# A change to a kernel

A Trainium2 kernel in Tile. Each change is traced through the code before it is run; then its result is given, and at the end why.

## The kernel

This version passes the check below. Parts that the changes do not touch are left out, as marked.

~~~python
from contextlib import ExitStack, contextmanager
import concourse.bass as bass
import concourse.tile as tile
from concourse import mybir
from concourse.masks import make_identity
from concourse._compat import with_exitstack
F32 = mybir.dt.float32
BF16 = mybir.dt.bfloat16
I32 = mybir.dt.int32
U8 = mybir.dt.uint8
F8 = mybir.dt.float8e4
F32R = mybir.dt.float32r
# ... lines 13 to 16 left out
def binary(
# ... lines 18 to 22 left out
    adj_t: bass.AP,
# ... lines 24 to 36 left out
):
    nc = tc.nc
    P = 128
    N, D = x.shape
    assert D == P
    T = -(-N // P)
    TF = N // P
    NPAD = T * P
# ... lines 45 to 48 left out
    BLK = list(zip(CUTS[:-1], CUTS[1:]))
    E0 = [(c, min(c + 512, N)) for c in range(0, N, 512)]
    TILES = [range(c // P, min(c // P + 4, T)) for c, _ in E0]
    NB = len(E0)
    CUT = 3 * 512
    NLAST = 4
    def rows(t):
        return min(P, N - t * P)
    def cols(t):
        return slice(t * P, (t + 1) * P)
    def vcols(t):
        return slice(t * P, t * P + rows(t))
    def tiles_of(b):
        return slice(TILES[b][0], TILES[b][-1] + 1)
    def spans(b):
        lo = E0[b][0]
        return slice(lo, lo + len(TILES[b]) * P)
    nc.scalar.preload_act_table_set("natural_log_exp_and_others")
    dram = ctx.enter_context(tc.tile_pool(name="dram", bufs=1, space=bass.MemoryType.DRAM))
    const = ctx.enter_context(tc.tile_pool(name="const", bufs=1))
    big = ctx.enter_context(tc.tile_pool(name="big", bufs=1))
# ... lines 70 to 92 left out
    def load(name, shape, src, queue):
        t = const.tile(shape, F32, name=name)
        queue.dma_start(t, src)
        return t
    def vectors(name, vs, queue):
        row = const.tile([len(vs), P], F32, name=name + "_r")
        for i, v in enumerate(vs):
            queue.dma_start(row[i : i + 1, :], v.rearrange("(o p) -> o p", o=1))
# ... lines 101 to 123 left out
    row_b = big.tile([P, NPAD], F32, name="row_b")
# ... lines 125 to 133 left out
    def layernorm(b, dst, factor=None):
# ... lines 135 to 142 left out
        for q, t in enumerate(TILES[b]):
# ... lines 144 to 162 left out
    odd = const.tile([P, T], F32, name="odd")
    nc.gpsimd.memset(odd, 0.0)
# ... lines 165 to 172 left out
    def fill(src, t):
        a = stream.tile([P, N], F32, tag="a", name="a")
        if rows(t) < P:
            nc.gpsimd.memset(a, 0.0)
        nc.sync.dma_start(a[: rows(t), :], src[t * P : t * P + rows(t), :])
        return a
    def convert(t, a):
        return nc.scalar.activation(adjt8[: rows(t), t, :], a[: rows(t), :], AF.Sign, saturate=False)
# ... lines 181 to 183 left out
    AFTER = {4 + 2 * i: t for i, t in enumerate(EARLY)}
    SUMMED = [t for t in range(T - 2) if t % 2 == 0]
    @contextmanager
    def in_order():
# ... lines 188 to 192 left out
        for k, ins in enumerate(traced):
# ... lines 194 to 204 left out
    with ExitStack() as s0:
# ... lines 206 to 217 left out
        ahead_a = {t: fill(adj_t, t) for t in FIRST_T}
        for b in range(NB):
# ... lines 220 to 228 left out
            nc.scalar.activation(row_b[:, spans(b)], p[:, :w], AF.Exp, scale=0.8)
            for half in range(0, len(TILES[b]), 2):
                p = acc_bank(2 + done % 2)
                done += 1
                ts = slice(TILES[b][half], TILES[b][half] + 2)
                pv = p[:, : 2 * (P + 2)].rearrange("p (t w) -> p t w", w=P + 2)
                for q in range(2):
                    nc.tensor.matmul(pv[:, q, :], hT[:, cols(half + q)], w0_ext, start=True, stop=True)
# ... lines 237 to 247 left out
        accs = [acc_bank(b) for b in range(NB)]
# ... lines 249 to 269 left out
        for t in range(T):
            a = fill(adj, t)
            taus[t] = []
            for h, (h0, h1) in enumerate(((0, CUT), (CUT, N))):
                tau = edge.tile([P, h1 - h0], F32, tag=f"tau{h}", name=f"tau{h}")
                taus[t].append(tau)
                nc.vector.scalar_tensor_tensor(
                    tau, row_b[:, h0:h1], sg[:, t : t + 1], a[:, h0:h1], ALU.max, ALU.mult
                )
                if t == SUMMED[0]:
                    nc.vector.tensor_scalar_mul(acc_d[:, h0:h1], tau, es[:, t : t + 1])
                elif t in SUMMED:
                    nc.vector.scalar_tensor_tensor(
                        acc_d[:, h0:h1], tau, es[:, t : t + 1], acc_d[:, h0:h1], ALU.mult, ALU.add
                    )
                if t < T - 2:
                    for b in range(3 * h, 3 * h + 3):
                        numerators(hw[:, t, :], taus[t], b, t == 0, False)
                if t not in SUMMED:
                    den_sums(esw[:, t], tau, h, t == T - 1 and h == 1)
                if t == SUMMED[-1] + 1:
                    den_sums(one_hot, acc_d, h)
            a8 = l0.tile([P, N], F8, tag="a8", name="a8", bufs=2)
            tc.keep_in_program_order(
                nc.scalar.activation(a8, a, AF.Sign, accum_out=deg[:, t : t + 1], saturate=False)
            )
            nc.gpsimd.dma_start(adj8_d[cols(t), :], a8)
            if t in AFTER:
                u = AFTER[t]
                convert(u, fill(adj_t, u))
            if t == 6:
                w1_sb = load("w1_sb", [P, P], w1, nc.sync)
                wn_sb = load("wn_sb", [P, P], w_n, nc.sync)
                wc_sb = load("wc_sb", [P, P], w_c, nc.sync)
                w3_sb = load("w3_sb", [P, P], w3, nc.sync)
            if t == 8:
                a3s = vectors("a3s", (a3[0, :P], a3[0, P:]), nc.sync)
                vecs = vectors("vecs", (b_n, b_c, gamma, beta), nc.sync)
            if t == 10:
                wn_t = transposed("wn_t", wn_sb)
                wc_t = transposed("wc_t", wc_sb)
                w3_ext = with_scores("w3_ext", w3_sb, transposed("w3_t", w3_sb), a3s)
    streaming.close()
# ... lines 313 to 320 stand in the diff
    def halves(hi, lo, src, b):
        ts = tiles_of(b)
        n = len(TILES[b])
        nc.vector.tensor_copy(hi[:, ts, :], src[:, :n, :])
        nc.vector.tensor_sub(lo[:, ts, :], src[:, :n, :], hi[:, ts, :].bitcast(F32))
    def ln_stats(b):
        ts = tiles_of(b)
        for t in TILES[b]:
            nc.vector.bn_stats(st[:, t, :], xs[:, t, :])
        for t in TILES[b]:
            nc.vector.bn_aggr(mv[:, t, :], st[:, t, :])
        inv_sqrt(rstd[:, ts], mv[:, ts, 1], 1e-5)
    def ln_scale(b, factor=None):
        ts = tiles_of(b)
        if factor is not None:
            nc.vector.tensor_mul(rstd[:, ts], rstd[:, ts], factor[:, ts])
        nc.vector.scalar_tensor_tensor(shift[:, ts], mv[:, ts, 0], -1.0, rstd[:, ts], ALU.mult, ALU.mult)
    def ln_apply(b, dst):
        for q, t in enumerate(TILES[b]):
            nc.scalar.activation(
                dst[:, q, :], xs[:, t, :], AF.Relu, bias=shift[:, t : t + 1], scale=rstd[:, t : t + 1]
            )
    def rounded(src, lo, hi, eng):
        m = cast.tile([P, 2048], F32R, tag="m", name="m")
        if eng is nc.scalar:
            nc.scalar.copy(m[:, : hi - lo], src[:, lo:hi])
        else:
            nc.vector.tensor_copy(m[:, : hi - lo], src[:, lo:hi])
        return m
    def to_row(b, acc, eng):
        lo, hi = E0[b]
        (nc.scalar.copy if eng is nc.scalar else nc.vector.tensor_copy)(row_b[:, lo:hi], acc[:, : hi - lo])
    PASSES = ([0, 1, 2, 3], [4, 5])
    first_p, second_p = PASSES
    PHASES = [first_p, second_p, first_p, second_p]
    SLOTS = 4 * T
    width = [sum(E0[b][1] - E0[b][0] for b in p) / 512 for p in PHASES]
    TICK = [sum(width[: k // T]) * T + width[k // T] * (k % T) for k in range(SLOTS)]
    due = [[] for _ in range(SLOTS)]
    def put(tick, f, *args):
        k = max(k for k in range(SLOTS) if TICK[k] <= tick or k == 0)
        due[k].append((tick, len(due[k]), f, args))
# ... lines 363 to 368 left out
    den_sb = edge.tile([66, 512], F32, tag="den_sb", name="den_sb", bufs=1)
    rden = small.tile([P, 4, 2, 3], F32, tag="rden", name="rden", bufs=1)
    st2 = small.tile([P, NB, 6], F32, tag="st2", name="st2", bufs=1)
    tot = small.tile([P, 8], F32, tag="tot", name="tot", bufs=1)
    zs, y0 = {}, {}
    def turn0(b):
        zs[b] = p = bank()
        turned_flat(p, row_b[:, spans(b)], b)
    def add0(b):
        p = zs.pop(b)
        for q, t in enumerate(TILES[b]):
            r = rows(t)
            nc.vector.scalar_tensor_tensor(
                xs[:r, t, :], p[:r, cols(q)], rden[:r, q, b // 3, b % 3 : b % 3 + 1], xs[:r, t, :], ALU.mult, ALU.add
            )
    def norm0(b):
        ln_scale(b, dis)
        y0[b] = normed()
        ln_apply(b, y0[b])
    def halves0(b):
        halves(y_hi, y_lo, y0.pop(b), b)
    def ahead(t):
        late[t] = fill(adj_t, t)
    def degrees():
        nc.vector.scalar_tensor_tensor(rdeg, deg, 0.0, deg, ALU.is_equal, ALU.add)
        nc.vector.reciprocal(rdeg, rdeg)
        p = bank()
        nc.tensor.transpose(p[:T, :P], rdeg, ident)
        nc.vector.tensor_copy(rdeg_t, p[:T, :P])
        nc.sync.dma_start(rdeg_d.rearrange("(t p) -> t p", p=P), rdeg_t)
        nc.vector.tensor_add(bias, vecs[:, 0:1], vecs[:, 1:2])
    tiles_m = {}
    groups = {}
    WIDE = 16
    def load_group(base, g):
        a = stream.tile([P, N], F32, tag="a", name="a")
        k = WIDE if base else 4
        end = N if base else E0[first_p[-1]][1]
        w = end - base if base else N
        v = a.bitcast(F8)[:, : k * w].rearrange("p (q i) -> p q i", q=k)
        n = min(k, T - k * g)
        o = 0 if base else base
        nc.sync.dma_start(
            v[:, :n, o : o + end - base],
            adj8_d[k * g * P : (k * g + n) * P, base:end].rearrange("(q p) i -> p q i", p=P),
        )
        for q in range(n):
            groups[base, k * g + q] = v[:, q, o : o + end - base]
# ... lines 417 to 423 stand in the diff
            by_act = t % 3 == 2
        else:
            by_act = t % 3 == 0
        return nc.scalar if by_act else nc.vector
    def prepare(k):
        if k >= SLOTS:
            return
        phase, t = divmod(k, T)
        base, end = E0[PHASES[phase][0]][0], E0[PHASES[phase][-1]][1]
        if phase < 2:
            tiles_m[k] = rounded(adjt8[:, t, :], base, end, cast_engine(k))
        else:
            tiles_m[k] = rounded(groups[base, t], 0, end - base, cast_engine(k))
    def add_own(k):
        phase, t = divmod(k, T)
        if phase > 1:
            return
        base, end = E0[PHASES[phase][0]][0], E0[PHASES[phase][-1]][1]
        own = vcols(t)
        if base <= own.start < end:
            r = rows(t)
            o = slice(own.start - base, own.stop - base)
            m = tiles_m[k]
            nc.vector.tensor_add(m[:r, o], m[:r, o].bitcast(F32), ident[:r, :r])
    sums_of = {}
    def add_products(k, blocks, pop=True):
        phase, t = divmod(k, T)
        parts = (y_hi, y_lo) if phase < 2 else (h2_hi, h2_lo)
        base = E0[PHASES[phase][0]][0]
        if (phase, blocks[0]) not in sums_of:
            for b in blocks:
                sums_of[phase, b] = acc_bank(b)
        for b in blocks:
            lo, hi = E0[b]
            for i, part in enumerate(parts):
                nc.tensor.matmul(
                    sums_of[phase, b][:, : hi - lo],
                    part[:, t, :],
                    tiles_m[k][:, lo - base : hi - base],
# ... lines 463 to 465 left out
    def weigh1(b):
        zs[b] = p = bank()
        for q in range(len(TILES[b])):
            nc.tensor.matmul(
                p[:, cols(q)], row_b[:, spans(b)][:, cols(q)], w1_sb, start=True, stop=True
            )
    def relu1(b):
        p = zs.pop(b)
        y0[b] = o = lay.tile([P, 4, P], F32, tag="o", name="o", bufs=1)
        for q, t in enumerate(TILES[b]):
            r = rows(t)
            nc.scalar.activation(o[:r, q, :], p[:r, cols(q)], AF.Relu, scale=dis[:r, t : t + 1])
    def add1(b):
        o = y0.pop(b)
        n = len(TILES[b])
        f = [t for t in TILES[b] if t < TF]
        full = slice(f[0], f[-1] + 1)
        nc.vector.tensor_add(xs[:, full, :], xs[:, full, :], o[:, : len(f), :])
        if len(f) < n:
            nc.vector.tensor_add(xs[:TAIL, TF, :], xs[:TAIL, TF, :], o[:TAIL, n - 1, :])
    def norm1(b):
        ln_scale(b)
        h2[b] = normed()
        ln_apply(b, h2[b])
    def halves1(b):
        halves(h2_hi, h2_lo, h2[b], b)
    def turn1(b):
        zs[b] = p = bank()
        turned(p, h2.pop(b), b)
    def copy1(b):
        p = zs.pop(b)
        w = len(TILES[b]) * P
        y0[b] = hT = lay.tile([P, 512], F32, tag="hT", name="hT2")
        nc.scalar.copy(hT[:, :w], p[:, :w])
    def centre1(b):
        lo, hi = E0[b]
        zs[b] = p = bank()
        nc.tensor.matmul(p[:, : hi - lo], wc_t, y0.pop(b)[:, : hi - lo], start=True, stop=True)
    def bias1(b):
        lo, hi = E0[b]
        nc.scalar.activation(row_b[:, lo:hi], zs.pop(b)[:, : hi - lo], AF.Identity, bias=bias)
    def mean2(b):
        lo, hi = E0[b]
        w = hi - lo
        agg = lay.tile([P, 512], F32, tag="hT", name="agg")
        phase = 2 if b in first_p else 3
        nc.vector.tensor_mul(agg[:, :w], sums_of[phase, b][:, :w], rdeg_row[0][:, lo:hi])
        zs[b] = p = bank()
        nc.tensor.matmul(p[:, :w], wn_t, agg[:, :w], start=True, stop=True)
    def add2(b):
        lo, hi = E0[b]
# ... lines 517 to 522 stand in the diff
        nc.sync.dma_start(rdeg_row[0], rdeg_d[:N].partition_broadcast(P))
    def store_t(g):
        n = min(4, TF - 4 * g)
        nc.sync.dma_start(
            adjt8_d[4 * g * P : (4 * g + n) * P, :].rearrange("(q p) i -> p q i", p=P),
            adjt8[:, 4 * g : 4 * g + n, :].bitcast(U8),
        )
# ... lines 530 to 539 stand in the diff
        def last_numerators(b):
            for t in (T - 2, T - 1):
                numerators(hw_last[:, t - T + 2, :], taus[t], b, False, t == T - 1)
        last_numerators(0)
        for g in range(3):
            nc.vector.tensor_copy(den_sb[32 * g : 32 * g + 2, :], den[32 * g : 32 * g + 2, :])
        to_row(0, accs[0], nc.scalar)
        last_numerators(1)
        dent = bank()
        for q in range(4):
            nc.tensor.transpose(dent[:, q * 66 : (q + 1) * 66], den_sb[:, cols(q)], ident[:66, :66])
        dent_v = dent[:, : 4 * 66].rearrange("p (q r) -> p q r", r=66)
        for g in range(3):
            nc.vector.reciprocal(rden[:, :, :, g], dent_v[:, :, 32 * g : 32 * g + 2])
        turn0(0)
        to_row(1, accs[1], nc.scalar)
        add0(0)
        ln_stats(0)
        last_numerators(2)
        prepare(1)
        convert(LATE[0], late[LATE[0]])
        ahead(LATE[3])
        turn0(1)
        add0(1)
# ... lines 564 to 569 stand in the diff
        halves0(0)
        last_numerators(5)
        convert(LATE[1], late[LATE[1]])
        ahead(LATE[4])
        to_row(4, accs[4], nc.vector)
        to_row(5, accs[5], nc.vector)
        edge_pool.__exit__(None, None, None)
        lay_pool = tc.tile_pool(name="lay", bufs=2, side="right", reuse_waits="tile")
        lay = lay_pool.__enter__()
        h2_hi = lay.tile([P, T, P], F32R, tag="h2_hi", name="h2_hi", bufs=1)
        h2_lo = lay.tile([P, T, P], F32R, tag="h2_lo", name="h2_lo", bufs=1)
        put(0, norm0, 1)
        put(4, halves0, 1)
        for b in range(2, NB):
            o = 16 * b - 28
            put(o, turn0, b)
            put(o, add0, b)
            put(o + 4, ln_stats, b)
            put(o + 8, norm0, b)
            put(o + 16, halves0, b)
        for i, t in enumerate(LATE[2:]):
            put(2 + 8 * i, lambda t: convert(t, late[t]), t)
            if i + 5 < len(LATE):
                put(2 + 8 * i, ahead, LATE[i + 5])
        put(56, degrees)
        b_tick, l2_tick, l2b_tick = TICK[T], TICK[2 * T], TICK[3 * T]
        for b in range(NB):
            eng = nc.vector if b % 2 else nc.scalar
            put(b_tick - 0.1 if b in first_p else l2_tick - 0.1, lambda b, e: to_row(b, sums_of[b // 4, b], e), b, eng)
            o = b_tick + 3 + 14 * b
            for after, f in (
                (0, weigh1), (1, relu1), (6, add1), (7.5, ln_stats), (13, norm1), (17, halves1),
                (17, turn1), (18, copy1), (20, centre1), (22, bias1),
            ):
                put(o + after, f, b)
        put(b_tick + 2, load_group, 0, 0)
        put(b_tick + 4, load_group, 0, 1)
# ... lines 607 to 625 stand in the diff
            for _, _, f, args in sorted(due[k], key=lambda d: d[:2]):
                f(*args)
        for b in second_p:
            for k in range(SLOTS - NTAIL2, SLOTS):
                add_products(k, [b])
            mean2(b)
# ... lines 632 to 637 stand in the diff
    inv_sqrt(tot[:, 4:5], tot[:, 1:2], 1e-5)
    nc.vector.tensor_mul(tot[:, 5:6], vecs[:, 2:3], tot[:, 4:5])
    nc.vector.scalar_tensor_tensor(tot[:, 2:3], tot[:, 0:1], -1.0, tot[:, 5:6], ALU.mult, ALU.mult)
    nc.vector.tensor_add(tot[:, 6:7], tot[:, 2:3], vecs[:, 3:4])
    CH = P - 4
    NC = T
    NE = T
    NS = 2 * NE
    NW = NC - 1
    NV = 5
    FAR_DOWN = float(1 << 16)
    xw_d = dram.tile([NPAD, D], F32, name="xw_d")
    pre_d = dram.tile([4 * NC, N], F32R, name="pre_d")
    ctwo_d = dram.tile([NS * P], F32, name="ctwo_d")
    const3 = ctx.enter_context(tc.tile_pool(name="const3", bufs=1, side="right"))
    def iota(name, shape, pattern, mult, base=0):
        o = const3.tile(shape, F32, name=name)
        nc.gpsimd.iota(o, pattern, base=base, channel_multiplier=mult, allow_small_or_imprecise_dtypes=True)
        return o
    def const_op(name, shape, op, *args, dtype=F32):
        o = const3.tile(shape, dtype, name=name)
        op(o, *args)
        return o
    node = iota("node", [P, T], [[P, T]], 1)
    by_ch = iota("by_ch", [P, NC + 1], [[CH, NC + 1]], 0)
    lane = iota("lane", [P, P], [[1, P]], 0)
    part = iota("part", [P, 1], [[0, 1]], 1)
    others = iota("others", [P, T], [[P, T]], -1, base=P - 1)
    nc.vector.tensor_scalar_add(others[:, TF:], others[:, TF:], float(TAIL - P))
    ts_ = nc.vector.tensor_scalar
    valid = const_op("valid", [P, T], ts_, node, float(N), None, ALU.is_lt)
    far = const_op("far", [P, T], ts_, valid, -1.0, 3.0e4, ALU.add, ALU.mult)
    lane_b = const_op("lane_b", [P, P], nc.vector.tensor_copy, lane, dtype=BF16)
    ones_b = const3.tile([P, P], BF16, name="ones_b")
    nc.vector.memset(ones_b, 1.0)
    before = const_op("before", [P, P], ts_, lane, part, None, ALU.is_gt, dtype=BF16)
    b_of = const3.tile([P, 1], F32, name="b_of")
    v_of = const3.tile([P, 1], F32, name="v_of")
    ge_v = const_op("ge_v", [P, NV], ts_, by_ch[:, :NV], float(NC) / CH, None, ALU.mult)
# ... lines 677 to 679 left out
    is_b = const_op("is_b", [P, NC], ts_, lane[:, :NC], b_of, None, ALU.is_equal)
# ... lines 681 to 688 left out
    for i in range(3):
# ... lines 690 to 692 left out
        ts_(hit, lane[:, 1 : 2 * NW + 1], row_of, None, ALU.is_equal)
# ... lines 694 to 696 left out
    for o, m in ((0, is_lo), (1, is_hi)):
        ts_(m, part, float(CH + o), None, ALU.is_equal)
        two = const_op(f"two{o}", [P, 1], ts_, part, float(CH + 2 + o), None, ALU.is_equal)
# ... lines 700 to 705 left out
    pick_b = const3.tile([P, NB, NB], BF16, name="pick_b")
    nc.vector.memset(pick_b, 0.0)
    for b in range(NB):
        nc.vector.memset(pick_b[:, b, b : b + 1], 1.0)
    none_b = const3.tile([P, NB], BF16, name="none_b")
    nc.vector.memset(none_b, 0.0)
    plan = ctx.enter_context(tc.tile_pool(name="plan", bufs=1, side="right", reuse_waits="tile"))
    xw_i = plan.tile([P, NE], I32, name="xw_i")
    row_i = plan.tile([P, NS], I32, name="row_i")
    pre_i = plan.tile([P, NS], I32, name="pre_i")
    sig = plan.tile([P, NE], F32, name="sig")
    c_two = plan.tile([P, NE, 2], F32, name="c_two")
# ... lines 718 to 742 left out
    nc.tensor.matmul(rk[:NB, :], none_b, ones_b[:, None, :].to_broadcast([P, 4, P]), start=True, stop=False)
    def diagonal(b):
        for q, t in enumerate(TILES[b]):
            r = rows(t)
            own = tabs.tile([P, P], BF16, tag="own", name="own", bufs=4)
            nc.vector.scalar_tensor_tensor(
                own[:r, :r], row_b[:r, vcols(t)], r_of[:r, t : t + 1], before[:r, :r], ALU.is_ge, ALU.mult,
                accum_out=tied[:r, t : t + 1],
            )
            nc.tensor.matmul(
                rk[:NB, q * P : q * P + r], pick_b[:r, b, :], own[:r, :r], start=False, stop=(t == T - 1)
            )
    def ranks(b):
        for t in TILES[b]:
            if not t:
                continue
            r = rows(t)
            bits = tabs.tile([P, N], BF16, tag="bits", name="bits", bufs=3)
            if t > 5:
                ts_(bits[:r, : t * P], row_b[:r, : t * P], r_of[:r, t : t + 1], None, ALU.is_gt)
                junk = tabs.tile([P, N], BF16, tag="junk", name="junk", bufs=1)
                nc.scalar.activation(
                    junk[:r, : t * P], bits[:r, : t * P], AF.Identity, accum_out=rowsum[:r, t : t + 1]
                )
            else:
                ts_(
                    bits[:r, : t * P], row_b[:r, : t * P], r_of[:r, t : t + 1], None, ALU.is_gt, ALU.add,
                    accum_out=rowsum[:r, t : t + 1],
                )
            for k in range(NB):
                x0, x1 = E0[k][0], min(E0[k][1], t * P)
                if x1 > x0:
                    nc.tensor.matmul(rk[:NB, : x1 - x0], pick_b[:r, k, :], bits[:r, x0:x1], start=False, stop=False)
        diagonal(b)
    h3s, xws3 = {}, {}
    def refresh(b):
# ... lines 779 to 784 left out
        nc.scalar.activation(z[:, : hi - lo], row_b[:, lo:hi], AF.Relu, bias=tot[:, 6:7], scale=tot[:, 5:6])
# ... lines 786 to 798 left out
    def project(b):
# ... lines 800 to 802 left out
        turned(p, h3s.pop(b), b)
# ... lines 804 to 806 left out
        for half in range(0, n, 2):
            p = bank()
            us = slice(ts.start + half, ts.start + half + 2)
            pv = p[:, : 2 * (P + 2)].rearrange("p (t w) -> p t w", w=P + 2)
            for q in range(2):
                nc.tensor.matmul(pv[:, q, :], hT[:, cols(half + q)], w3_ext, start=True, stop=True)
# ... lines 813 to 815 left out
            for q in range(2):
                t = us.start + q
                nc.scalar.mul(xw[:, half + q, :], pv[:, q, :P], c_scale[:, t : t + 1])
# ... lines 819 to 831 left out
        nc.scalar.copy(row_b[:, spans(b)], p[:, : n * P])
    tc.keep_in_program_order(nc.scalar.preload_act_table_set("natural_log_exp_and_others"))
    refresh(0)
    for b in range(NB):
        if b + 1 < NB:
# ... lines 837 to 840 left out
    ranks(NB - 1)
    rank_pool.__exit__(None, None, None)
    merge = prep.enter_context(tc.tile_pool(name="merge", bufs=1, side="right", reuse_waits="tile"))
    def pieces(name, x, n):
        out = []
        for i in range(n):
            h = tab.tile([P, T], BF16, name=f"{name}{i}")
            nc.vector.tensor_copy(h, x)
            out.append(h)
# ... lines 850 to 865 left out
    nc.vector.tensor_copy(rk_sb[:NB], rk[:NB])
    p = bank()
    for q in range(4):
        nc.tensor.transpose(p[:, q * 8 : q * 8 + NB], rk_sb[:NB, cols(q)], ident[:NB, :NB])
# ... lines 870 to 889 left out
    at_edge = tt("at_edge", [P, T, NC], over(rank, NC), along(by_ch[:, :NC], NC), ALU.is_equal, tag="w3")
# ... lines 891 to 897 left out
    SUMB = [acc_bank(b) for b in range(NB)]
# ... lines 899 to 927 left out
    for t in range(8):
        sums(t, range(NB))
# ... lines 930 to 946 left out
    nc.vector.scalar_tensor_tensor(head, d_idx, 0.0, donor, ALU.is_equal, ALU.mult)
    d_all = tt("d_all", [P, 1], d_key[:, NC - 1 :], d_over[:, NC - 1 :], ALU.add)
    none = tt("none", [P, 1], d_idx[:, NC - 1 :], donor[:, NC - 1 :], ALU.add)
    nc.vector.scalar_tensor_tensor(d_all, none, 0.0, d_all, ALU.is_equal, ALU.subtract)
# ... lines 951 to 963 left out
    def column(name, values, test=None):
        o, v = row(name, 1), row(name + "_v")
        if test is None:
            nc.vector.scalar_tensor_tensor(v[:KB], values[:KB], 1.0, is_b[:KB], ALU.mult, ALU.mult, accum_out=o[:KB])
        else:
            nc.vector.scalar_tensor_tensor(
                v[:KB], key[:KB], test[:KB], values[:KB], ALU.is_lt, ALU.mult, accum_out=o[:KB]
# ... lines 971 to 982 left out
    for i, m in enumerate((ones, by_row, by_own)):
# ... lines 984 to 998 left out
    ts_(early[:NC], lane[:NC, :NE], order_c[:NC], n_own_c[:NC], ALU.is_ge, ALU.mult)
    p = bank()
    nc.tensor.matmul(p[:, :NE], ones[:NC], early[:NC], start=True, stop=True)
    at_e = row("at_e")
    nc.vector.scalar_tensor_tensor(at_e, lane[:, :NE], float(P), p[:, :NE], ALU.mult, ALU.subtract)
# ... lines 1004 to 1008 left out
    sel = tab.tile([P, NE, 2], F32, name="sel")
    ts_(sel[:KB, :, 1], lane[:KB, 1 : NE + 1], order_c[:KB], None, ALU.is_equal)
# ... lines 1011 to 1021 left out
    chunk = tab.tile([P, NE, 2], F32, name="chunk")
# ... lines 1023 to 1029 left out
    at = row("at", T)
    nc.vector.tensor_reduce(at, place, AX.X, ALU.add)
    past = tt("past", [P, T, NC], over(at, NC), along(row_at, NC), ALU.is_ge, tag="w3")
# ... lines 1033 to 1035 left out
    nc.vector.tensor_add(pos, pos, at)
    ts_(at, at, 0.0, FAR_DOWN, ALU.is_lt, ALU.mult)
    nc.vector.tensor_add(pos, pos, at)
# ... lines 1039 to 1048 left out
    def lanes_of(name, slot):
        o = tab.tile([P, T, P], BF16, name=name)
        for t in range(T):
            ts_(o[:, t, :], lane_b, slot[:, t : t + 1], None, ALU.is_equal)
        return o
    def spread(name, onehot, values):
        o = tab.tile([P, T, len(values), NC], BF16, name=name)
        for i, v in enumerate(values):
# ... lines 1057 to 1075 left out
    for t in range(8, T - NTAIL):
        sums(t, range(NB))
    ohst = tt("ohst", [P, T, NE], over(step, NE), along(lane[:, :NE], NE), ALU.is_equal, BF16)
# ... lines 1079 to 1091 left out
    second = tt("second", [P, NE], chunk[:, :, 1], c_chunk, ALU.is_equal)
    gone = tt("gone", [P, NE], c_tab, second, ALU.mult)
# ... lines 1094 to 1100 left out
    ts_(empty, c_chunk, 0.0, float(N), ALU.is_equal, ALU.mult)
    node_f = tt("node_f", [P, NE], jt[:, 3 * NC : 4 * NC], jt[:, 4 * NC : 5 * NC], ALU.add)
# ... lines 1103 to 1116 left out
    for i, pair in enumerate(pairs):
# ... lines 1118 to 1120 left out
        for h, b in enumerate(pair):
# ... lines 1122 to 1133 left out
        for o, part_sb in ((0, pre_hi), (2 * NC, pre_lo)):
            for h, queue in enumerate((nc.sync, nc.scalar)):
                x0 = h * HALF + lo
                queue.dma_start(
                    pre_d[o : o + 2 * NC, x0 : x0 + w].bitcast(F32), part_sb[64 * h : 64 * h + 2 * NC, lo:hi]
                )
    nc.scalar.activation(row_b[:, :N], row_b[:, :N], AF.Exp, scale=-0.99)
    prep.close()
    gstack.close()
    pin = tc.keep_in_program_order
# ... lines 1144 to 1151 left out
    nc.vector.scalar_tensor_tensor(scale, deg, 0.0, r_exp, ALU.not_equal, ALU.mult)
    cast = ctx.enter_context(tc.tile_pool(name="wide", bufs=3, side="right", reuse_waits="tile"))
    slot = ctx.enter_context(tc.tile_pool(name="slot", bufs=1, reuse_waits="tile"))
# ... lines 1155 to 1189 left out
            z, lower = density_tiles()
            for q in range(2):
                exponents(s0 + q, p[:, s0 * P :], z, lower, q)
            densities(s0, z, lower)
    c_rows = {}
    def fetch_c(s0):
        c_rows[s0] = p = steps.tile([P, 2 * P], F32, tag="c_row", name="c_row", bufs=3)
        nc.sync.dma_start(p, ctwo_d[s0 * P : (s0 + 2) * P].partition_broadcast(P))
    rows8, rows_r, xws = {}, {}, {}
    def fetch(q):
        g = plan.tile([P, N], U8, tag="g8", name="g8", bufs=6)
        pin(gather(g[:CH], adjt8_d[:, :], row_i[:CH, q : q + 1]))
        rows8[q] = g
    def fetch_pre(q):
        r = rows_r[q] = steps.tile([P, N], F32R, tag="r", name="r", bufs=4)
        pin(gather(r[CH:, :], pre_d[:, :], pre_i[: P - CH, q : q + 1]))
    def fetch_xw(s):
        w = xws[s] = last.tile([P, P], F32, tag="xw", name="xw", bufs=5)
        pin(gather(w, xw_d[:, :], xw_i[:, s : s + 1]))
    def widen(q):
        g = rows8.pop(q).bitcast(F8)
        ins = nc.vector.tensor_copy(rows_r[q][:CH], g[:CH])
        tc.keep_in_program_order(ins)
    ys_acc = [acc_bank(b) for b in range(NB)]
    waiting = {}
    def spread_value(s, b):
        lo, hi = E0[b]
        m = nc.tensor.matmul(
            ys_acc[b][:, : hi - lo], xws[s], waiting[s][:, lo:hi], start=(s == 0), stop=(s == NE - 1)
        )
        tc.keep_in_program_order(m)
    for q in range(6):
        fetch(q)
    for q in range(4):
        fetch_pre(q)
    for s in range(2):
        fetch_xw(s)
    for q in range(2):
        widen(q)
# ... lines 1229 to 1246 stand in the diff
    def weigh(s, lo, hi):
        if s not in waiting:
            waiting[s] = last.tile([P, N], F32, tag="e", name="e", bufs=3)
        pin(
            nc.vector.scalar_tensor_tensor(
                waiting[s][:, lo:hi], row_b[:, lo:hi], sig[:, s : s + 1], lns[s][:, lo:hi], ALU.max, ALU.mult
            )
        )
    for s in range(NE):
        coming = FIRST + 2 * s
        if coming + 4 < NS:
            fetch_c(coming + 4)
        if coming < NS:
            z, lower = density_tiles()
        if s + 2 < NE:
            fetch_xw(s + 2)
        for q in (2 * s + 2, 2 * s + 3):
            if q < NS:
                widen(q)
        lns[s] = steps.tile([P, N], F32, tag="ln", name="ln", bufs=2)
        for b, (lo, hi) in enumerate(E0):
            num = bank()
            for i in range(4):
                d, a = dense[2 * s + i // 2][i % 2], rows_r[2 * s + i // 2]
                pin(nc.tensor.matmul(num[:, : hi - lo], d, a[:, lo:hi], start=(i == 0), stop=(i == 3)))
            pin(nc.scalar.activation(lns[s][:, lo:hi], num[:, : hi - lo], AF.Ln, bias=tiny))
            if b == 0 and s:
                invert(s - 1, CUT, N)
                weigh(s - 1, CUT, N)
            if coming < NS and 1 <= b <= 2:
                exponents(coming + b - 1, c_rows[coming], z, lower, b - 1)
            if b == 2:
# ... lines 1279 to 1292 stand in the diff
                invert(s, 1024, CUT)
                weigh(s, 0, CUT)
            if s > 1:
                spread_value(s - 2, b)
        for q in (2 * s + 4, 2 * s + 5):
            if q < NS:
                fetch_pre(q)
        for q in (2 * s + 6, 2 * s + 7):
            if q < NS:
                fetch(q)
        if s >= NE - 3:
            for t in range(2 * (s - NE + 3), 2 * (s - NE + 4)):
                soon[t] = plan.tile([P, N], U8, tag="g8", name="a8", bufs=6)
                pin(nc.scalar.dma_start(soon[t], adjt8_d[cols(t), :]))
    for lo, hi in E0[3:]:
        invert(NE - 1, lo, hi)
        weigh(NE - 1, lo, hi)
    for b in range(NB):
        spread_value(NE - 2, b)
    lp.close()
    a8 = {}
    fin = ctx.enter_context(tc.tile_pool(name="fin", bufs=1, reuse_waits="tile"))
    f_hi = fin.tile([P, T, D], F32R, name="f_hi")
    f_lo = fin.tile([P, T, D], F32R, name="f_lo")
    work = ctx.enter_context(tc.tile_pool(name="fwork", bufs=2, reuse_waits="tile"))
    proof = ctx.enter_context(tc.tile_pool(name="proof", bufs=1, reuse_waits="tile"))
    n_soon = len(soon)
    for t0 in range(n_soon, T, 4):
        n = min(4, TF - t0)
        a8[t0] = fin.tile([P, 4, N], F8, name=f"a8_{t0}")
        nc.sync.dma_start(
            a8[t0][:, :n, :].bitcast(U8), adjt8_d[t0 * P : (t0 + n) * P, :].rearrange("(q p) i -> p q i", p=P)
        )
    assert n < 4
    nc.gpsimd.memset(a8[t0][:, n, :].bitcast(I32), 0)
    nc.sync.dma_start(a8[t0][:TAIL, n, :].bitcast(U8), adjt8_d[TF * P :, :])
    ready, held = {}, {}
    def rows_of(t):
        if t in soon:
            return soon[t].bitcast(F8)
        q = (t - n_soon) % 4
        return a8[t - q][:, q, :]
    def copied(b, acc, eng):
        held[b] = yT = work.tile([P, 512], F32, tag="yT", name="yT")
        w = E0[b][1] - E0[b][0]
        if w % P:
            nc.gpsimd.memset(yT[:, w:], 0.0)
        (nc.scalar.copy if eng is nc.scalar else nc.vector.tensor_copy)(yT[:, :w], acc[:, :w])
    def turn3(b):
        yT, held[b] = held[b], bank()
        turned_flat(held[b], yT, b)
    def scaled(b):
        n = len(TILES[b])
        y = work.tile([P, 4, P], F32, tag="h2", name="y")
        nc.vector.tensor_tensor(
            y[:, :n, :],
            held.pop(b)[:, : n * P].rearrange("p (t d) -> p t d", d=P),
            scale[:, tiles_of(b), None].to_broadcast([P, n, P]),
            ALU.mult,
        )
        halves(f_hi, f_lo, y, b)
    def add3(b):
        p = held.pop(b)
        t0 = TILES[b][0]
        f = len([t for t in TILES[b] if t < TF])
        nc.vector.tensor_add(
            xs[:, t0 : t0 + f, :].rearrange("p t d -> p (t d)"),
            xs[:, t0 : t0 + f, :].rearrange("p t d -> p (t d)"),
            p[:, : f * P],
        )
        nc.sync.dma_start(
            out[t0 * P : (t0 + f) * P, :].rearrange("(t p) d -> p t d", p=P), xs[:, t0 : t0 + f, :]
        )
        if f < len(TILES[b]):
            nc.vector.tensor_add(xs[:TAIL, TF, :], xs[:TAIL, TF, :], p[:TAIL, cols(f)])
            nc.sync.dma_start(out[TF * P :, :], xs[:TAIL, TF, :])
    def prepare3(k):
        if k >= 2 * T:
# ... lines 1371 to 1377 stand in the diff
        base = E0[PASSES[k // T][0]][0]
        for b in blocks:
            lo, hi = E0[b]
            for i, half in enumerate((f_hi, f_lo)):
                nc.tensor.matmul(
                    accs[b][:, : hi - lo],
                    half[:, t, :],
                    ready[k][:, lo - base : hi - base],
                    start=t == 0 and i == 0,
                    stop=t == T - 1 and i == 1,
# ... lines 1388 to 1405 stand in the diff
            stages.setdefault(T + 4 + 4 * b, []).append(lambda b=b: add3(b))
        for k in range(2 * T):
            prepare3(k + 2)
            if k in (0, T):
                for b in PASSES[k // T]:
# ... lines 1411 to 1420 stand in the diff
        for b in second_p:
            for k in range(2 * T - NTAIL3, 2 * T):
                add_tile(accs, k, [b])
            copied(b, accs[b], nc.vector if b % 2 else nc.scalar)
            if b > second_p[0]:
                turn3(b - 1)
                add3(b - 1)
        turn3(b)
        add3(b)
    odd_all = small.tile([P, 1], F32, tag="odd_all", name="odd_all")
    nc.vector.tensor_reduce(odd_all, odd, AX.X, ALU.add)
    p = bank()
    nc.tensor.matmul(p[:1, :1], odd_all, ones[:, 0:1], start=True, stop=True)
    ts_(flag, p[:1, :1], 0.0, None, ALU.is_gt)
@with_exitstack
def general(
    ctx: ExitStack,
    tc: tile.TileContext,
    x: bass.AP,
    adj: bass.AP,
    adj_t: bass.AP,
    w0: bass.AP,
    att_src: bass.AP,
    att_dst: bass.AP,
    w1: bass.AP,
    w_n: bass.AP,
    b_n: bass.AP,
    w_c: bass.AP,
    b_c: bass.AP,
    gamma: bass.AP,
    beta: bass.AP,
    w3: bass.AP,
    a3: bass.AP,
    out: bass.AP,
):
    nc = tc.nc
    P = 128
    N, D = x.shape
    T = -(-N // P)
    TF = N // P
    NPAD = T * P
# ... lines 1462 to 1464 left out
    NB = len(E0)
    def rows(t):
        return min(P, N - t * P)
# ... lines 1468 to 1476 left out
    def accumulators():
        return [ps_acc.tile([P, 512], F32, tag=f"acc{b}", name=f"acc{b}") for b in range(NB)]
# ... lines 1479 to 1492 left out
    hT, yT, row_a, row_b = (wide("g_" + n) for n in ("hT", "yT", "row_a", "row_b"))
    for w in (yT, row_a, row_b):
# ... lines 1495 to 1501 left out
    def vectors(name, vs):
        row = keep.tile([len(vs), P], F32, name=name + "_r")
        for i, v in enumerate(vs):
# ... lines 1505 to 1568 left out
    def fetch(src, t):
        a = rot.tile([P, N], F32, tag="a", name="a")
        nc.sync.dma_start(a[: rows(t), :], src[t * P : t * P + rows(t), :])
        return a
    def product(moving, stationary):
        accs = accumulators()
        for t in range(T):
            m, r = moving(t), rows(t)
            for b, (lo, hi) in enumerate(E0):
# ... lines 1578 to 1581 left out
    def kept(dst, accs):
        for b, (lo, hi) in enumerate(E0):
# ... lines 1584 to 1595 left out
    def tau(t, squared):
        a, r = fetch(adj, t), rows(t)
        e = rot.tile([P, N], F32, tag="e", name="e", bufs=1)
        if squared:
            nc.scalar.activation(e[:r], a[:r], AF.Identity, accum_out=deg[:r, t : t + 1])
# ... lines 1601 to 1606 left out
    kept(row_b, product(lambda t: tau(t, False), lambda t: ones))
    nc.vector.reciprocal(row_b[:, :N], row_b[:, :N])
    nc.vector.tensor_mul(yT[:, :N], yT[:, :N], row_b[:, :N])
    for t in range(T):
        r = rows(t)
# ... lines 1612 to 1619 left out
    def plus_one(t):
        a, r = fetch(adj_t, t), rows(t)
# ... lines 1622 to 1625 left out
    for t in range(T):
        r = rows(t)
# ... lines 1628 to 1634 left out
    nc.vector.scalar_tensor_tensor(rdeg, deg, 0.0, deg, ALU.is_equal, ALU.add)
# ... lines 1636 to 1643 left out
    st2 = keep.tile([P, NB, 6], F32, name="g_st2")
    for b, (lo, hi) in enumerate(E0):
# ... lines 1646 to 1648 left out
        nc.scalar.activation(row_b[:, lo:hi], p[:, : hi - lo], AF.Identity, bias=bias)
        nc.vector.bn_stats(st2[:, b, :], row_b[:, lo:hi])
# ... lines 1651 to 1656 left out
    nc.scalar.activation(yT[:, :N], row_b[:, :N], AF.Relu, bias=tot[:, 6:7], scale=tot[:, 5:6])
    for t in range(T):
        r = rows(t)
# ... lines 1660 to 1664 left out
    score_row(row_b, w3_ext, 1)
    nc.vector.memset(yT, 0.0)
    for s in range(T):
        r = rows(s)
        def density(k):
            d = rot.tile([P, P], F32, tag="d", name="d", bufs=4)
            exp_slope(d, row_a[:, cols(s)], hs[:, k, P + 1 : P + 2], 0.01, rows(k))
            return d
        accs = product(lambda k: fetch(adj_t, k), density)
        e = rot.tile([P, N], F32, tag="e", name="e", bufs=1)
        exp_slope(e, row_b[:, :N], hs[:, s, P : P + 1], 0.01, P)
        for b, (lo, hi) in enumerate(E0):
            w = hi - lo
            v = rot.tile([P, 512], F32, tag="v", name="v")
            nc.vector.tensor_scalar(v[:, :w], accs[b][:, :w], 0.0, None, ALU.not_equal)
# ... lines 1680 to 1690 left out
    kept(yT, product(lambda t: fetch(adj_t, t), lambda t: hn[:, t, :]))
    for t in range(T):
        r = rows(t)
# ... lines 1694 to 1697 left out
def kernel_body(tc, *args):
    nc = tc.nc
    with tc.tile_pool(name="verdict", bufs=1) as verdict:
# ... lines 1701 to 1705 left out
_INS = [
    "x", "adj", "adj_t", "L0_gnn_weight", "L0_gnn_att_src", "L0_gnn_att_dst", "L1_gnn_weight", "L2_gnn_W_n",
# ... lines 1708 to 1710 left out
def kernel(**inputs):
# ... lines 1712 to 1717 left out
    inputs = dict(inputs, adj_t=_np.asarray(inputs["adj"]).T)
    arrays, args = {}, []
    for name in _INS:
        a = _np.ascontiguousarray(inputs[name])
        arrays[f"in_{name}_dram"] = a
        args.append(nc.dram_tensor(f"in_{name}_dram", a.shape, _mybir.dt.from_np(a.dtype), kind="ExternalInput").ap())
    for i, (shape, dtype) in enumerate(_OUTS):
        dt = _mybir.dt.from_np(_np.dtype(dtype))
        args.append(nc.dram_tensor(f"out_{i}_dram", shape, dt, kind="ExternalOutput").ap())
# ... lines 1727 to 1731 left out
~~~

## The check

Each version is built for the chip and then run in the instruction-level simulator with its race detector on. The run must end, and the outputs must be finite and agree with the reference within bounds. A version can fail by a data race, a semaphore race, a deadlock, NaN or inf, wrong values, a read of memory that it has not written, or a refusal by the build. The simulator fills memory that was never written with NaN and refuses most reads of bytes that still belong to an earlier tile. Tile gives a tile its slot at its first write; tiles of one tag take their slots in the order in which the code first writes them, while other ready work may be reordered; a deadlock over slots is found when the kernel is built.

## Change 1, to the kernel above

~~~diff
--- before.py
+++ after.py
@@ -313,8 +313,8 @@
     stream = mid.enter_context(tc.tile_pool(name="stream2", bufs=3, reuse_waits="tile"))
     late = {t: None for t in LATE}
     ys = mid.enter_context(tc.tile_pool(name="ys", bufs=1, reuse_waits="tile"))
-    y_hi = ys.tile([P, T, P], F32R, name="y_hi")
-    y_lo = ys.tile([P, T, P], F32R, name="y_lo")
+    y_hi = ys.tile([P, T, P], F32R, tag="y_hi", name="y_hi")
+    y_lo = ys.tile([P, T, P], F32R, tag="y_lo", name="y_lo")
     cast = mid.enter_context(tc.tile_pool(name="cast", bufs=3, reuse_waits="tile"))
     def normed():
         return cast.tile([P, 4, P], F32, tag="y", name="y", bufs=2)
@@ -417,7 +417,7 @@
     def cast_engine(k):
         phase, t = divmod(k, T)
         if phase == 0:
-            by_act = k < 2 or (k > 15 and k % 2 == 0)
+            by_act = k < 2 or k in (8, 12) or (k > 15 and k % 2 == 0)
         elif phase == 3:
             by_act = t % 3 != 2
         elif phase == 1:
@@ -517,6 +517,20 @@
         w = hi - lo
         nc.vector.tensor_add(row_b[:, lo:hi], row_b[:, lo:hi], zs.pop(b)[:, :w])
         nc.vector.bn_stats(st2[:, b, :], row_b[:, lo:hi])
+    unchecked = list(range(T))
+    proofs = []
+    def fetch_check(pool, tag, queue):
+        t = unchecked.pop(0)
+        a = pool.tile([P, N], F32, tag=tag, name="chk")
+        r = rows(t)
+        proofs.append(
+            lambda: nc.vector.scalar_tensor_tensor(
+                a[:r], a[:r], 1.0, a[:r], ALU.is_equal, ALU.not_equal, accum_out=odd[:r, t : t + 1]
+            )
+        )
+        return queue.dma_start(a[:r, :], adj_t[t * P : t * P + r, :])
+    def check():
+        return proofs.pop(0)()
     rdeg_row = []
     def load_rdeg():
         rdeg_row.append(stream.tile([P, N], F32, tag="a", name="rdeg_row"))
@@ -530,10 +544,10 @@
         if 4 * g + n == TF:
             nc.sync.dma_start(adjt8_d[TF * P :, :], adjt8[:TAIL, TF, :].bitcast(U8))
     with in_order():
+        nc.gpsimd.memset(den_sb, 0.0)
+        nc.gpsimd.memset(row_b[:, N:], 0.0)
         nc.vector.tensor_scalar_add(deg1, deg, 1.0)
         inv_sqrt(dis, deg1, 1e-8)
-        nc.gpsimd.memset(den_sb, 0.0)
-        nc.gpsimd.memset(row_b[:, N:], 0.0)
         for t in LATE[:3]:
             ahead(t)
         prepare(0)
@@ -564,6 +578,8 @@
         last_numerators(3)
         to_row(2, accs[2], nc.scalar)
         norm0(0)
+        add_own(0)
+        add_own(1)
         ln_stats(1)
         last_numerators(4)
         to_row(3, accs[3], nc.scalar)
@@ -607,19 +623,19 @@
         put(b_tick + 6, load_rdeg)
         for g in range(2, 6):
             put(l2_tick + 16 * (g - 1) - 8, load_group, 0, g)
-        for g in range(6):
-            put(l2_tick + 10 + 10 * g, store_t, g)
         put(l2_tick + 4 * 18, load_group, E0[second_p[0]][0], 0)
         put(l2_tick + 4 * 20, load_group, E0[second_p[0]][0], 1)
+        at = [24, 44, 62, 71, 80, 89, 100]
+        for i, o in enumerate(at):
+            put(l2_tick + (at[i - 2] + 0.5 if i > 1 else 2 + 4 * i), fetch_check, ys, ("y_hi", "y_lo")[i % 2], nc.sync)
+            put(l2_tick + o, check)
         for b in first_p:
             put(l2b_tick + 1 + 6 * b, mean2, b)
             put(l2b_tick + 5 + 6 * b, add2, b)
         NTAIL2 = 3
         for k in range(SLOTS):
             prepare(k + 2)
-            if k + 1 < SLOTS:
-                if k == 0:
-                    add_own(0)
+            if 0 < k < SLOTS - 1:
                 add_own(k + 1)
             if k < SLOTS - NTAIL2:
                 add_products(k, PHASES[k // T])
@@ -632,6 +648,8 @@
             if b != second_p[0]:
                 add2(second_p[0])
         add2(second_p[-1])
+    for g in range(-(-T // 4)):
+        store_t(g)
     lay_pool.__exit__(None, None, None)
     mid.close()
     nc.vector.bn_aggr(tot[:, 0:2], st2)
@@ -1229,18 +1247,6 @@
     first_densities()
     for s in range(2):
         fetch_c(FIRST + 2 * s)
-    unchecked = list(range(T))
-    def check(t, a):
-        r = rows(t)
-        return nc.vector.scalar_tensor_tensor(
-            a[:r], a[:r], 1.0, a[:r], ALU.is_equal, ALU.not_equal, accum_out=odd[:r, t : t + 1]
-        )
-    proofs = []
-    def fetch_check(pool, queue):
-        t = unchecked.pop(0)
-        a = pool.tile([P, N], F32, tag="slot", name="chk")
-        proofs.append(lambda: check(t, a))
-        return queue.dma_start(a[: rows(t), :], adj_t[t * P : t * P + rows(t), :])
     lns, soon = {}, {}
     def invert(s, lo, hi):
         pin(nc.scalar.activation(lns[s][:, lo:hi], lns[s][:, lo:hi], AF.Exp, scale=-1.0))
@@ -1279,14 +1285,9 @@
                 if coming < NS:
                     densities(coming, z, lower)
                 if s % 2 and s < NE - 1:
-                    pin(proofs.pop(0)())
-            if b == 2 and s % 2 == 0 and s < NE - 2:
-                pin(fetch_check(slot, nc.scalar))
-            if b == 2 and s == NE - 3:
-                pin(fetch_check(slot, nc.sync))
-            if b == 5 and s >= NE - 2:
-                pin(proofs.pop(0)())
-                pin(fetch_check(slot, nc.sync))
+                    pin(check())
+            if b == 2 and s % 2 == 0:
+                pin(fetch_check(slot, "slot", nc.scalar))
             if b == 3:
                 invert(s, 0, 1024)
             if b == 4:
@@ -1371,7 +1372,7 @@
             return
         half, t = divmod(k, T)
         blocks = PASSES[half]
-        by_act = k % 2 if k < 2 or half else k % 6
+        by_act = k % 2
         ready[k] = rounded(rows_of(t), E0[blocks[0]][0], E0[blocks[-1]][1], nc.scalar if by_act else nc.vector)
     def add_tile(accs, k, blocks):
         t = k % T
@@ -1388,18 +1389,20 @@
                 )
     NTAIL3 = 3
     with in_order():
-        fetch_check(proof, nc.sync)
+        fetch_check(proof, "slot", nc.sync)
         prepare3(0)
         prepare3(1)
-        for b in range(NB + 1):
-            if b < NB:
-                spread_value(NE - 1, b)
-                copied(b, ys_acc[b], nc.vector if b % 2 else nc.scalar)
-            if b:
-                turn3(b - 1)
-                scaled(b - 1)
+        for b in range(NB):
+            spread_value(NE - 1, b)
+            copied(b, ys_acc[b], nc.scalar)
+            if b in (2, 4):
+                turn3(b // 2 - 1)
+                scaled(b // 2 - 1)
         accs = {}
         stages = {}
+        for b in range(2, NB):
+            stages.setdefault(4 * b - 7, []).append(lambda b=b: turn3(b))
+            stages.setdefault(4 * b - 6, []).append(lambda b=b: scaled(b))
         for b in first_p:
             stages.setdefault(T + 1 + 4 * b, []).append(lambda b=b: copied(b, accs[b], nc.scalar if b % 2 else nc.vector))
             stages.setdefault(T + 3 + 4 * b, []).append(lambda b=b: turn3(b))
@@ -1411,10 +1414,10 @@
                     accs[b] = acc_bank(b)
             if k < 2 * T - NTAIL3:
                 add_tile(accs, k, PASSES[k // T])
-            if 2 < k < T and k % 2 and proofs:
-                proofs.pop(0)()
+            if 2 < k < T and k % 3 == 2 and proofs:
+                check()
                 if unchecked:
-                    fetch_check(proof if len(unchecked) % 2 else slot, nc.sync)
+                    fetch_check(slot if k % 2 else proof, "slot", nc.sync)
             for f in stages.pop(k, ()):
                 f()
         assert not proofs and not unchecked and not stages
~~~

### Trace

1. The diff, hunk by hunk.
 - `y_hi`, `y_lo` in pool `ys` (bufs=1) get explicit tags.
 - `cast_engine`, phase 0: k = 8 and 12 move to ScalarE.
 - `unchecked`, `proofs`, `fetch_check(pool, tag, queue)` and `check()` move up, ahead of `load_rdeg`.
 - The memsets of `den_sb` and `row_b[:, N:]` move ahead of `deg1`.
 - `add_own(0)`, `add_own(1)` move to just after `norm0(0)`; the loop calls `add_own(k + 1)` for 0 < k < SLOTS - 1.
 - Seven fetches and checks are put into phases 2 and 3, on tags `y_hi`/`y_lo`. `store_t` moves behind the loop.
 - The old check helpers go. In the s loop each even s fetches, and each odd s < NE - 1 checks.
 - `prepare3`: `by_act = k % 2`.
 - Final part: all `copied(b)` of the b loop go to ScalarE; only `turn3`/`scaled` of 0 and 1 stay in the b loop; blocks 2 to 5 go into `stages` at 4b-7 and 4b-6. Checks run at k % 3 == 2.

2. Sizes. `CH = P - 4` = 124 and `NC = T` bound N, and `n_soon` = 6 with `assert n < 4` fits T = 22. `NB` = 6 blocks (PASSES [0..3], [4,5]). T = 22 gives TILES of 4,4,4,4,4,2. The exact N is not printed; with TF = 21 the tail is short, and N = 2708 fits both 22 groups of 124 and 22 tiles. The steps below need only T = 22 and bufs values.

3. Tags `y_hi`/`y_lo`. The products of phase 0 and 1 are the last readers of `y_hi`, ending at k = 43. Is the first fetch earlier? `TICK[44]` is `l2_tick`, and the first put is at l2_tick + 2, so it lands in k = 44 after `add_products(43)`. A [P, N] F32 tile is at most N*4 bytes against T*P*4 = 11264, so it fits the slot.

4. Order of the seven. Fetches at +2, +6, 24.5, 44.5, 62.5, 71.5, 80.5; checks at 24, 44, 62, 71, 80, 89, 100. Each fetch from the third on follows the check of two tiles back, which held the same tag (0→2, 1→3, 4 after 2, and so on). `sorted(due[k], key=lambda d: d[:2])` keeps tick order inside a slot. `proofs` empties after seven, with 15 in `unchecked`. `t`, `r`, `a` are locals of each call, so no late binding. `odd` is zeroed at the top and `a[:r]` is both written by the DMA and read, so nothing unwritten is read.

5. s loop. Even s = 0, 2, ..., 20 gives 11 fetches, odd s = 1..19 gives 10 checks; each fetch into `slot` (one slot) follows the check of the previous tile. After the loop: 4 unchecked, 1 proof pending. `fetch_check(proof, "slot", nc.sync)` leaves 3 and 2.

6. Final checks: k = 5, 8, 11, 14, 17. At k = 5 the `slot` tile is checked and `slot` refilled (k odd); k = 8 checks `proof` and refills it; k = 11 `slot` again; 14 and 17 check the last two. The assert `not proofs and not unchecked` holds.

7. `add_own(0)`, `add_own(1)`: `tiles_m[0]` and `tiles_m[1]` come from `prepare(0)` and `prepare(1)`, both issued earlier. The loop then starts at `add_own(2)` for k = 1 and ends at 87; no call is lost or doubled. The memset moves touch tiles nothing in between uses.

8. `store_t` behind the loop: it reads `adjt8` before `mid.close()`, and the later gathers read `adjt8_d` through tracked DRAM tiles. `range(-(-22 // 4))` is 6 groups, as before. In the last, n = 1 and 4*5 + 1 = TF, so the tail is stored too.

9. Values in the final part: does `scaled(b)` come before its tiles are used? Block 2 (tiles 8 to 11) is scaled at k = 2, block 3 (12 to 15) at 6, block 4 (16 to 19) at 10, block 5 (20, 21) at 14. All precede their `add_tile`.

10. Slots of `yT`. `work` has `bufs=2`, and `copied` takes `work.tile([P, 512], F32, tag="yT", name="yT")` with no bufs of its own, so there are two slots. The only reader of a `yT` is `turn3(b)`. In the old loop `turn3(b - 1)` followed `copied(b)`, so copy b needed `turn3(b - 2)`, already issued. In the new one:
 - copied(2) needs turn3(0), which PE reaches after spread_value(NE - 1, 2): no dependence back on copied(2).
 - copied(3) needs turn3(1), issued by PE after spread values 3 and 4. These write ys_acc[3], ys_acc[4], which exist already.
 - copied(4) needs turn3(2), at stage 1, behind add_tile of k = 0 and 1. Those need `accs` 0 to 3 (freed by copies 0 to 3), `ready[0]`, `ready[1]` and `scaled(0)`. All can run.
 - copied(5) needs turn3(3), at stage 4*3-7 = 5, behind add_tile of k = 2, 3, 4, 5.

11. Can PE reach k = 5 while copied(5) is blocked? `add_tile(accs, 3, ...)` reads `ready[3]`, made by `prepare3(k + 2)` at k = 1. With `by_act = k % 2`, 3 % 2 = 1, so it is an `nc.scalar.copy`. In the code it comes after all six `copied` calls, which are on ScalarE too: `copied(b, ys_acc[b], nc.scalar)`. `ready[5]` is on ScalarE as well.

12. Closing the chain under `with in_order():`. ScalarE: copied(5) → prepare3(3). PE: add_tile(3) → add_tile(5) → turn3(3). Then prepare3(3) → add_tile(3) by data, and turn3(3) → copied(5) by slot release. That is a cycle. The Trainium skill states that ScalarE is strict FIFO and that matmuls start and complete in program order, so once issued so, nothing on the chip breaks it.

13. Could the scheduler lift prepare3(3) over copied(5)? Outside `in_order` it could, since it is ready work of another tag. The body of `in_order` is left out; its name and `for k, ins in enumerate(traced)` point to order edges over the traced instructions. If those edges hold per engine, the move is excluded. Moving turn3(3) before add_tile(3) on PE is excluded alike.

14. Weighing. The check bookkeeping, tag reuse and moved `add_own`/`store_t` close by steps 3 to 9. The `yT` ring is the one that does not: the third live `yT` waits on a transpose parked behind products that need a later ScalarE cast. It would be found while slots are given out at build, before any run. The residual doubt is the unseen body of `in_order`. The forecast is a deadlock over the two `yT` slots.

Verdict before the run: it deadlocks (chance of passing: 17 in 100).

### Result

The version deadlocked.

~~~text
DeadlockException: Deadlock detected!
Tile yT_5430 (needed by I-5431, InstMemset from kernel.py::1340) is waiting for a slot of tag 'yT' (without tag= or offset=, a tile's tag is its name) of pool 'fwork' (bufs=2); all of that tag's slots are held by yT_5415, yT_5418.
Tile chk_5507 (needed by I-5508, InstDMACopy from kernel.py::531) is waiting for a slot of tag 'slot' of pool 'slot' (bufs=1); all of that tag's slots are held by chk_5271.
If the tiles on a line above must be live at the same time, raise bufs= for their tag or give some of them another tag.
  line 1730, in kernel: with _tile.TileContext(nc) as tc:
~~~

## Trying a fix

Steps 10 to 12 found it. yT_5430, with the memset that only a partial block gets, is block 5; yT_5415 and yT_5418 hold blocks 3 and 4. chk_5507, waiting on chk_5271, is the refill at k = 5, stuck behind the same ring.

~~~diff
--- before.py
+++ after.py
@@ -1395,5 +1395,6 @@
         for b in range(NB):
             spread_value(NE - 1, b)
-            copied(b, ys_acc[b], nc.scalar)
+            if b < 4:
+                copied(b, ys_acc[b], nc.scalar)
             if b in (2, 4):
                 turn3(b // 2 - 1)
@@ -1402,4 +1403,6 @@
         stages = {}
         for b in range(2, NB):
+            if b > 3:
+                stages.setdefault(4 * b - 9, []).append(lambda b=b: copied(b, ys_acc[b], nc.scalar))
             stages.setdefault(4 * b - 7, []).append(lambda b=b: turn3(b))
             stages.setdefault(4 * b - 6, []).append(lambda b=b: scaled(b))
~~~

Copies 4 and 5 now come at k = 7 and 11, after the transposes of blocks 2 and 3 at k = 1 and 5, and before their own at 9 and 13. Two yT slots suffice, with no added space. The second-pass accumulators take banks 4 and 5 only at k = 22. The remaining risk is another slot or order fault that this deadlock hid, in left-out pools or the moved checks; it seems the smaller chance. Chance of passing: 86 in 100.

The patched version passed the check.

The run confirms that the deferred copies clear the deadlock, the `chk_5507` wait with it; the patched version was not run on a chip. The patch cures the fault. It gives up copying blocks 4 and 5 ahead of the products, so their `ys_acc` banks stay occupied until stages 7 and 11.

## Why change 1 failed

The rule, from the message: a tag's tile waits until one of its `bufs` slots is released, so the release may not depend on work ordered behind that tile's first write. Before the change, `turn3(b - 1)` followed `copied(b)` in the same loop: at most two `yT` tiles were unread, and no `add_tile` product stood before the transpose that frees a slot.

On a chip. The build stops while the instructions are being ordered, so no program exists and nothing reaches a chip.

The trace in hindsight. The verdict before the run was right, and steps 10 to 12 decided it. They leave out that the waiting first write is the Pool memset of block 5; the ScalarE copy writes other columns (`yT[:, :w]`) of the same tile and needs the same slot, so the cycle stands. Step 13 rested on the left-out body of `in_order`; the result fits its reading.

To carry over. When readers of a rotating tag are moved from a loop into later stages, count the tiles left unread at each first write against `bufs`, then check whether the delayed reader waits for work queued behind that write.
